# A change to a kernel

A Trainium2 kernel in raw Bass. Each change is traced through the code before it is run; then its result is given, and at the end why.

## The inputs

From the reference program:

~~~python
kernel_name = 'mk_prb_d2_jaxref_r8_22b6f9'
~~~

The reference program's inputs, by name, type and shape:

~~~text
L0_attn_x: float32 [16, 512, 128]
L0_attn_w_qkv: float32 [128, 3072]
L0_attn_w_out: float32 [1024, 128]
L0_attn_b_out: float32 [128]
L0_ffn_ln_gamma: float32 [128]
L0_ffn_ln_beta: float32 [128]
L0_ffn_fc1_q: int32 [128, 512]
L0_ffn_fc1_scales: float32 [1, 512]
L0_ffn_fc1_bias: float32 [512]
L0_ffn_fc2_q: int32 [512, 128]
L0_ffn_fc2_scales: float32 [4, 128]
L0_ffn_fc2_bias: float32 [128]
L1_attn_Wq: float32 [128, 128]
L1_attn_Wk: float32 [128, 128]
L1_attn_Wv: float32 [128, 128]
L1_attn_Wo: float32 [128, 128]
L1_attn_lambda_q1: float32 [8]
L1_attn_lambda_k1: float32 [8]
L1_attn_lambda_q2: float32 [8]
L1_attn_lambda_k2: float32 [8]
L1_attn_ln_w: float32 [16]
L1_attn_ln_b: float32 [16]
L1_ffn_ln_gamma: float32 [128]
L1_ffn_ln_beta: float32 [128]
L1_ffn_fc1_q: int32 [128, 512]
L1_ffn_fc1_scales: float32 [1, 512]
L1_ffn_fc1_bias: float32 [512]
L1_ffn_fc2_q: int32 [512, 128]
L1_ffn_fc2_scales: float32 [4, 128]
L1_ffn_fc2_bias: float32 [128]
~~~

## The kernel

This version passes the check below. Parts that the changes do not touch are left out, as marked.

~~~python
import math
from contextlib import ExitStack
import numpy as np
import concourse.bass as bass
from concourse import mybir
F32 = mybir.dt.float32
F32R = mybir.dt.float32r
BF16 = mybir.dt.bfloat16
I32 = mybir.dt.int32
ACT = mybir.ActivationFunctionType
ALU = mybir.AluOpType
AXIS = mybir.AxisListType
NB = 16
T = 512
D = 128
P = 128
NT = T // P
FF = 512
NF = FF // P
H0, DH = 16, 64
NPAIR = H0 // 2
INNER = H0 * DH
H1, DS = 8, 8
NS = 2 * H1
DV = 2 * DS
NG = 4
GS = NS // NG
LN_EPS = 1e-5
RMS_EPS = 1e-8
LAMBDA_INIT = 0.8 - 0.6 * math.exp(-0.3 * 12)
SLOPES = [2.0 ** (-0.5 * (h + 1)) for h in range(H0)]
MASKED = -3.0e38
WIDTH = [T - P * k for k in range(NT)]
OFFS = [sum(WIDTH[:k]) for k in range(NT)]
PT0 = sum(WIDTH)
ROW_KEY = 64
ROW_MAX = 96
def tables():
    half = np.arange(0, DS, 2, dtype=np.float32) / np.float32(DS)
    inv_freq = (np.float32(1.0) / np.power(np.float32(10000.0), half)).astype(np.float32)
    freqs = (np.arange(T, dtype=np.float32)[:, None] * inv_freq[None, :]).astype(np.float32)
    freqs = np.repeat(freqs, 2, axis=-1).astype(np.float64)
    sign = np.where(np.arange(DS) % 2 == 0, -1.0, 1.0)
    cos = np.cos(freqs).T
    sin = np.sin(freqs).T * sign[:, None]
    rope = np.stack([np.tile(cos, (NS, 1)), np.tile(sin, (NS, 1))], 1)
    causal = np.zeros((P, T), np.float32)
    q, k = np.arange(P)[:, None], np.arange(P)[None, :]
    causal[:, T - P:] = np.where(k > q, np.float32(MASKED), np.float32(0))
    qscale = np.zeros((P, NPAIR), np.float32)
    for p in range(NPAIR):
        for j in range(2):
            qscale[DH * j:DH * (j + 1), p] = DH ** -0.5 / SLOPES[2 * p + j]
    return {
        "t_rope": rope.astype(np.float32),
        "t_causal": causal,
        "t_causalT": np.ascontiguousarray(causal[:, T - P:].T),
        "t_qscale": qscale,
        "t_key": np.arange(T, dtype=np.float32)[None, :],
        "t_ident": np.eye(P, dtype=np.float32),
    }
NU = NS * NT
GU = GS * NT
ROWS_AT = 2
KEY_LAG = GU + 10
HEADS_AT = GU + 3
OUT_AT = GU + 8
NORM_LAG = 6
PV_AT = 1
LN_AT = NU
HT_AT = NU + 12
SPLIT_AT = NU + 5
MXB = 3
STB = 2
def l1_rows(t):
    g, r = divmod(t - ROWS_AT, GU)
    return g - 1 if r == 0 and 1 <= g <= NG else None
def l1_heads(t, at, last=NG - 1):
    g, r = divmod(t - KEY_LAG - at, GU)
    return g if r == 0 and 0 <= g < last else None
L1_STEPS = NU + KEY_LAG
ENTRY_QK = ["xnT0", "hT0", "q0", "k0"]
ENTRY_V = [f"v{n}" for n in range(2 * NT)]
ENTRY_ALL = ENTRY_QK + ENTRY_V + [f"ya{f}" for f in range(NF)] + ["fa"]
HT0_AT, QK_AT = 4, 7
V_EARLY = 3
def pj_order():
    order = []
    for s in range(NPAIR + 2):
        if 1 <= s <= NPAIR:
            order.append(f"m{s - 1}")
        if s + 1 < NPAIR:
            order += [f"q{s + 1}", f"k{s + 1}"]
        if s == NPAIR:
            order += ENTRY_QK
        if s == NPAIR + 1:
            order += ENTRY_V[:V_EARLY]
        if s >= 2 and s % 2 == 1:
            order.append(f"l{(s - 3) // 2}")
    order += ENTRY_V[V_EARLY:] + ["wo0"] + [f"ya{f}" for f in range(NF)]
    order += ["xnT1", "rq", "rqs", "rk", "rks", "vals", "fa"]
    for t in range(L1_STEPS):
        if (g := l1_rows(t)) is not None:
            order.append(f"n{g}")
        if (g := l1_heads(t, OUT_AT)) is not None:
            order.append(f"o{g}")
        if t == HT_AT:
            order.append("hT1")
    order += ["yb0", "yb1", f"o{NG - 1}", "yb2", "yb3", "oT", "fb", "wo1"]
    return order
N_PSET = 7
N_VSET = 4
N_VPREP = 19
PJ = {name: n for n, name in enumerate(pj_order())}
PJ_USES = len(PJ)
PJ_ENTRY = {name: n for n, name in enumerate(ENTRY_ALL)}
assert PJ_USES % 2 == 0
def build_program(nc, a, out):
    ctx = ExitStack()
    with ctx:
        def sb(name, shape, dt=F32):
            return ctx.enter_context(nc.sbuf_tensor(name, shape, dt))
        def ps(name):
            return ctx.enter_context(nc.psum_tensor(name, [P, T], F32))
        def sem(name):
            return ctx.enter_context(nc.semaphore(name))
        ident = sb("ident", [P, P])
        causal = sb("causal", [P, T])
        rope = sb("rope", [P, 2, T])
        qscale = sb("qscale", [P, NPAIR])
        identb = sb("identb", [P, P], BF16)
        causalb = sb("causalb", [P, P], BF16)
        ones = sb("ones", [P, 32])
        minus_half = sb("minus_half", [P, 16])
        wqkv = sb("wqkv", [P, 3 * INNER])
        wout = sb("wout", [P, NPAIR, D])
        w1 = sb("w1", [P, 2, FF])
        w2 = sb("w2", [P, 2, NF * D])
        b1 = sb("b1", [P, 2, NF])
        b1h = sb("b1h", [P, 2, NF])
        gamma = sb("gamma", [P, 2])
        beta = sb("beta", [P, 2])
        bias = sb("bias", [P, 2, D])
        w_l1 = sb("w_l1", [P, 6, D])
        lam_in = sb("lam_in", [P, 4, DS])
        lam_pr = sb("lam_pr", [P, 2, DS])
        lam_s = sb("lam_s", [P, 2])
        lam_e = sb("lam_e", [P, 2])
        lam_d = sb("lam_d", [P, 1])
        neglam = sb("neglam", [P, 1])
        lnw_in = sb("lnw_in", [P, 2, DV])
        lnw = sb("lnw", [P, 2, DV])
        x_in = sb("x_in", [P, NT, D])
        xacc = sb("xacc", [P, NT, D])
        xb = sb("xb", [P, NT, D])
        stats = sb("stats", [P, 2, NT, 6])
        mv = sb("mv", [P, 2, NT, 2])
        veps = sb("veps", [P, 2, NT])
        rstd = sb("rstd", [P, 2, NT])
        xnT = sb("xnT", [P, T])
        v0 = sb("v0", [P, NT, INNER])
        rawq = sb("rawq", [P, T])
        rawk = sb("rawk", [P, T])
        QA = sb("QA", [P, 3, 2, T], F32R)
        KA = sb("KA", [P, 3, 2, T], F32R)
        QB = sb("QB", [P, 3, 2, T], F32R)
        KB = sb("KB", [P, 3, 2, T], F32R)
        junk = sb("junk", [P, 2, T], BF16)
        mx = sb("mx", [P, 2, 16])
        mrow = sb("mrow", [16, 2, P], F32R)
        pt = sb("pt", [P, 4 * PT0])
        psums = sb("psums", [P, 4, T])
        tanh = psums[:, 0:2, :]
        xn1 = psums[:, 2, :].rearrange("p (t d) -> p t d", t=NT)
        hn1 = psums[:, 3, :].rearrange("p (t d) -> p t d", t=NT)
        xn0 = rawq[:, :].rearrange("p (t d) -> p t d", t=NT)
        hn0 = rawk[:, :].rearrange("p (t d) -> p t d", t=NT)
        hT0 = sb("hT0", [P, T])
        xnT1 = sb("xnT1", [P, T])
        hT = [hT0, xnT1]
        lsb = xnT1
        lcol = sb("lcol", [P, 16])
        rcol = sb("rcol", [P, 16])
        rbc = sb("rbc", [P, 2, T])
        big = sb("big", [P, NPAIR * T])
        keyrow = big[ROW_KEY:ROW_KEY + 1, 3 * INNER:3 * INNER + T]
        y = big[:, 0:NF * T].rearrange("p (f t) -> p f t", f=NF)
        att = big[:, :].rearrange("p (h t) -> p h t", h=NPAIR)
        rope_a, rope_b, rot, rest = (big[:, T * c:T * (c + 1)] for c in range(NF, 2 * NF))
        rbch = rbc[:, :, :].rearrange("p b t -> p (b t)").bitcast(BF16)
        parts = [[rbch[:, T * c:T * (c + 1)] for c in range(3)], [rbch[:, 3 * T:4 * T], junk[:, 0, :], junk[:, 1, :]]]
        oraw = big[:, 4 * T:6 * T].rearrange("p (b t) -> p b t", b=2)
        o1 = big[:, 6 * T:7 * T].rearrange("p (t d) -> p t d", t=NT)
        o1T = big[:, 7 * T:8 * T]
        QS = sb("QS", [P, NS, T], BF16)
        KS = sb("KS", [P, NS, T], BF16)
        nrow = sb("nrow", [16, 3, P], BF16)
        nrest = sb("nrest", [16, P])
        v1 = sb("v1", [P, NT, H1, 32])
        rinv = sb("rinv", [P, NT, GS, 1])
        onrm = sb("onrm", [P, NT, GS, DV])
        dif = sb("dif", [P, NT, 2, DV])
        sq = sb("sq", [P, NT, 2, DV])
        ms = sb("ms", [P, NT, 2, 1])
        mse = sb("mse", [P, NT, 2, 1])
        rms = sb("rms", [P, NT, 2, 1])
        od = sq
        ow = sb("ow", [P, NT, 2, DV])
        pj = [ps("pj0"), ps("pj1")]
        mxp = [ps(f"mx{n}") for n in range(MXB)]
        stp = [ps(f"st{n}") for n in range(STB)]
        op = ps("op")
        scr_r = nc.dram_tensor("scr_r", (NPAIR // 2, P, 16), F32).ap()
        scr_p = nc.dram_tensor("scr_p", (2, 3, DS, NS, T), BF16).ap()
        s_ld = sem("weights_loaded")
        s_pset = sem("pool_constants")
        s_vset = sem("vector_constants")
        s_vprep = sem("vector_prepared")
        s_aprep = sem("act_prepared")
        s_x = sem("x_loaded")
        s_lnv = sem("ln_vector_steps")
        s_lnp = sem("ln_pool_steps")
        s_pjf = [sem("pj0_full"), sem("pj1_full")]
        s_pje = [sem("pj0_free"), sem("pj1_free")]
        s_tanh = sem("tanh_done")
        s_y = sem("ffn_hidden_ready")
        s_res = sem("residual1_steps")
        s_rx = sem("residual0_steps")
        s_spa = sem("act_split")
        s_spv = sem("vector_split")
        s_mxf = sem("max_scores_ready")
        s_mxd = sem("row_max_done")
        s_mhi = sem("minus_max_high")
        s_mdma = [sem("max_rows_stored0"), sem("max_rows_stored1")]
        s_st = sem("key_scores_ready")
        s_exp = sem("exp_done")
        s_psum = sem("probs_added")
        s_psv = sem("probs_added_last_head")
        s_pv = sem("pv_done")
        s_pv1 = sem("pv1_tile_done")
        s_att = sem("attention_copied")
        s_ldma = sem("sums_spread")
        s_rc = sem("sums_inverted")
        s_rst = sem("inverse_stored")
        s_rb = sem("inverse_broadcast")
        s_nrm = sem("attention_normalised")
        s_nrmv = sem("last_pair_normalised")
        s_rot = sem("rope_steps")
        s_part = sem("parts_ready")
        s_pst = sem("parts_stored")
        s_stk = sem("stacks_filled")
        s_nth = sem("minus_max1_high")
        s_nt = sem("minus_max1_rest")
        s_nd = [sem("max1_rows_stored0"), sem("max1_rows_stored1")]
        s_or = sem("heads_copied")
        s_tl = sem("head_norm_steps")
        s_tlp = sem("head_norm_pool_steps")
        s_out = sem("result_stored")
        def pjn(name):
            n = len(ENTRY_ALL) + PJ[name]
            return n % 2, n // 2 + 1
        def entry(i, name):
            if i is None:
                return PJ_ENTRY[name] % 2, PJ_ENTRY[name] // 2 + 1
            b, u = pjn(name)
            return b, i * PB + u
        def before(i, l, n):
            if i is None:
                return 0
            return i * (2 * n) + n * (l + 1)
        def sequence(i):
            return 0 if i is None else i + 1
        PB = PJ_USES // 2
        HP = NPAIR // 2
        MXN = 8 * NPAIR + NS * NT
        L0N = 8 * NPAIR
        PSN = L0N - NT
        NSTK = 16 * 6
        stage = {}
        for n in range(4):
            stage[n] = (v0[:, n, 0:FF], v0[:, n, FF:2 * FF])
        b2_in = big[:, 4 * FF:4 * FF + 2 * D].rearrange("p (l d) -> p l d", l=2)
        bo_in = big[:, 4 * FF + 2 * D:4 * FF + 3 * D]
        causal_in = big[:, 3 * INNER + T:3 * INNER + T + P]
        loads = [
# ... lines 286 to 310 left out
        NLOAD = 16 * len(loads)
# ... lines 312 to 323 left out
            def inverse(i, g):
                sp.wait_ge(s_rc, i * HP + g + 1)
                sp.dma_start(scr_r[g], rcol[:, :]).then_inc(s_rst, 16)
                inverse_stored = sp.to_reg(i * (16 * HP) + 16 * (g + 1))
                rbc_used = sp.to_reg(i * (NPAIR - 1) + 2 * g) if g else 0
                sp.wait_ge(s_ld, NLOAD)
                sp.wait_ge(s_rst, inverse_stored)
                v = scr_r[g].rearrange("(p j c) e -> j p (c e)", p=2, j=2)
                if g:
                    sp.wait_ge(s_nrm, rbc_used)
                for j in range(2):
                    sp.dma_start(rbc[DH * j:DH * (j + 1), :, :], v[j:j + 1].broadcast_to([DH, 2, T])).then_inc(s_rb, 16)
# ... lines 336 to 394 left out
            def ln_scale(i, l, part):
                n = before(i, l, 4) + 2 * part
                mv_there = before(i, l, 24) + (8 if part == 0 else 20)
                mv_there = mv_there if i is None else pool.to_reg(mv_there)
                pool.wait_ge(s_pset, N_PSET)
                pool.wait_ge(s_lnv, mv_there)
                pool.tensor_scalar(veps[:, part, :], mv[:, part, :, 1], 1.0, LN_EPS, ALU.mult, ALU.add).then_inc(s_lnp, 1)
                pool.wait_ge(s_lnp, n + 1)
                pool.tensor_tensor(rstd[:, part, :], veps[:, part, :], minus_half[:, 0:NT], ALU.pow).then_inc(s_lnp, 1)
            def residual1(i):
                pool.wait_ge(s_lnv, before(i, 1, 24) + 12)
                pool.tensor_tensor(xacc[:, :, :], xacc[:, :, :], xn1, ALU.add).then_inc(s_res, 1)
                pool.wait_ge(s_res, i * 2 + 1)
                pool.tensor_tensor(xacc[:, :, :], xacc[:, :, :], bias[:, 1:2, :].broadcast_to([P, NT, D]), ALU.add).then_inc(s_res, 1)
            def normalise(i, p):
                pool.wait_ge(s_rb, i * (32 * HP) + 32 * (p // 2 + 1))
                pool.wait_ge(s_att, i * NPAIR + p + 1)
                pool.tensor_tensor(att[:, p, :], att[:, p, :], rbc[:, p % 2, :], ALU.mult).then_inc(s_nrm, 1)
# ... lines 413 to 458 left out
        def _(act):
# ... lines 460 to 468 left out
            def transposed(b, n, l, name):
                act.wait_ge(s_pjf[b], n)
                if name == "h":
                    act.activation(hT[l][:, :], pj[b][:, :], ACT.Identity, scale=gamma[:, l:l + 1],
                                   bias=beta[:, l:l + 1]).then_inc(s_pje[b], 1)
                else:
                    act.activation((xnT, xnT1)[l][:, :], pj[b][:, :], ACT.Copy).then_inc(s_pje[b], 1)
            def ffn_act(i, l, f):
                b, n = entry(i, f"y{'ab'[l]}{f}")
                act.wait_ge(s_pjf[b], n)
                if f >= 2:
                    act.wait_ge(s_y, before(i, l, NF) + f - 1)
                act.activation(tanh[:, f % 2, :], pj[b][:, :], ACT.Tanh, scale=0.5,
                               bias=b1h[:, l, f:f + 1]).then_inc(s_tanh, 1)
                act.activation(y[:, f, :], pj[b][:, :], ACT.Identity, bias=b1[:, l, f:f + 1]).then_inc(s_pje[b], 1)
            def values(i, lo, hi):
                for n in range(lo, hi):
                    b, m = entry(i, f"v{n}")
                    act.wait_ge(s_pjf[b], m)
                    act.activation(v0[:, n // 2, T * (n % 2):T * (n % 2 + 1)], pj[b][:, :], ACT.Copy).then_inc(s_pje[b], 1)
# ... lines 489 to 508 left out
            def split_in_loop(i, p):
                split(p, i, entry(i, f"q{p}"), entry(i, f"k{p}"), i * MXN + 8 * (p - 2) if p >= 3 else None)
            def entry_transposed(i, part):
                transposed(*entry(i, ("xnT0", "hT0")[part]), 0, "xh"[part])
            def entry_split(i):
                act.wait_ge(s_rx, 2 if i is None else i * 2 + 4)
                split(0, sequence(i), entry(i, "q0"), entry(i, "k0"), None if i is None else i * MXN + 8 * (NPAIR - 1))
            def copy_heads(i, g):
                act.wait_ge(s_pv1, i * NG * NT + NT * (g + 1))
                act.activation(oraw[:, g % 2, :], op[:, :], ACT.Copy).then_inc(s_or, 1)
# ... lines 519 to 524 left out
            with act.Fori(0, NB) as i:
                for s in range(NPAIR + 2):
# ... lines 527 to 540 left out
                    if 1 <= s <= NPAIR:
                        p = s - 1
                        for j in range(2):
# ... lines 544 to 547 left out
                            for k in range(NT):
# ... lines 549 to 551 left out
                                act.activation(pt[:, base + OFFS[k]:base + OFFS[k] + WIDTH[k]],
                                               stp[n % STB][:, c0:c0 + WIDTH[k]], ACT.Exp,
                                               scale=SLOPES[2 * p + j]).then_inc(s_exp, 1)
                                if s == NPAIR and 4 * j + k == HT0_AT:
                                    entry_transposed(i, 1)
                                if s == NPAIR and 4 * j + k == QK_AT:
                                    entry_split(i)
                    if s == NPAIR + 1:
# ... lines 560 to 602 left out
        def _(dve):
# ... lines 604 to 642 left out
            def ln_stats(i, l, part, inp):
                n = before(i, l, 24) + 12 * part
                for t in range(NT):
                    dve.bn_stats(stats[:, part, t, :], inp[:, t, :]).then_inc(s_lnv, 1)
                stats_there = n + 4 if i is None else dve.to_reg(n + 4)
                dve.wait_ge(s_vset, N_VSET)
                dve.wait_ge(s_lnv, stats_there)
                for t in range(NT):
                    dve.bn_aggr(mv[:, part, t, :], stats[:, part, t, :]).then_inc(s_lnv, 1)
            def ln_apply(i, l, part, inp, dst):
                n = before(i, l, 24) + 12 * part
                dve.wait_ge(s_lnv, n + 8)
                dve.wait_ge(s_lnp, before(i, l, 4) + 2 * part + 2)
                for t in range(NT):
                    dve.tensor_scalar(dst[:, t, :], inp[:, t, :], mv[:, part, t, 0:1], rstd[:, part, t:t + 1],
                                      ALU.subtract, ALU.mult).then_inc(s_lnv, 1)
                dve.wait_ge(s_lnv, n + 12)
            def layer_norm(i, l, part, inp, dst):
                ln_stats(i, l, part, inp)
                ln_apply(i, l, part, inp, dst)
# ... lines 663 to 675 left out
            def ffn_dve(i, l, f):
                b, n = entry(i, f"y{'ab'[l]}{f}")
                dve.wait_ge(s_tanh, before(i, l, NF) + f + 1)
                dve.wait_ge(s_pje[b], n)
                dve.scalar_tensor_tensor(out=y[:, f, :], in0=tanh[:, f % 2, :], scalar=1.0, in1=y[:, f, :],
                                         op0=ALU.add, op1=ALU.mult).then_inc(s_y, 1)
            def ffn_end(i, l, dst, src):
                b, n = entry(i, "f" + "ab"[l])
                dve.wait_ge(s_pjf[b], n)
                if l == 0:
                    dve.wait_ge(s_rx, 2 * sequence(i) + 2)
                else:
                    dve.wait_ge(s_res, i * 2 + 2)
                dve.tensor_tensor(dst[:, :, :], pj[b][:, :].rearrange("p (t d) -> p t d", t=NT), src[:, :, :],
                                  ALU.add).then_inc(s_pje[b], 1)
            def residual0(i):
                dve.tensor_tensor(x_in[:, :, :], x_in[:, :, :], xn0, ALU.add).then_inc(s_rx, 1)
                dve.wait_ge(s_rx, 2 * sequence(i) + 1)
                dve.tensor_tensor(x_in[:, :, :], x_in[:, :, :], bias[:, 0:1, :].broadcast_to([P, NT, D]), ALU.add).then_inc(s_rx, 1)
            def split_high(p, q_use, k_use, st_before):
                b = p % 3
                if st_before is not None:
                    dve.wait_ge(s_st, st_before)
                for t, raw, (bb, n) in ((QA, rawq, q_use), (KA, rawk, k_use)):
                    dve.wait_ge(s_pje[bb], n)
                    for j in range(2):
                        r = slice(DH * j, DH * (j + 1))
                        dve.tensor_copy(t[r, b, j, :], raw[r, :]).then_inc(s_spv, 1)
            def split_low(seq, p, n):
                b = p % 3
                which, j = divmod(n, 2)
                r = slice(DH * j, DH * (j + 1))
                o = slice(DH * (1 - j), DH * (2 - j))
                dve.wait_ge(s_spv, seq * L0N + 8 * p + n + 1)
                if which == 0:
                    dve.tensor_tensor(QA[o, b, j, :], rawq[r, :], QA[r, b, j, :].bitcast(F32), ALU.subtract).then_inc(s_spv, 1)
                else:
                    dve.tensor_tensor(KB[0:DH, b, j, :], rawk[r, :], KA[r, b, j, :].bitcast(F32), ALU.subtract).then_inc(s_spv, 1)
            def entry_split(i):
                split_high(0, entry(i, "q0"), entry(i, "k0"), None if i is None else i * MXN + 8 * (NPAIR - 1))
                for n in range(4):
                    split_low(sequence(i), 0, n)
            def inverse_sums(i, g):
                dve.wait_ge(s_ldma, i * (16 * HP) + 16 * (g + 1))
                if g:
                    dve.wait_ge(s_rst, i * (16 * HP) + 16 * g)
                dve.reciprocal(rcol[:, :], lcol[:, :]).then_inc(s_rc, 1)
# ... lines 723 to 738 left out
            def head_norm_b(i, g):
                n = i * 7 * NG + 7 * g
                dve.wait_ge(s_tlp, i * 2 * NG + 2 * g + 2)
                dve.tensor_tensor(od[:, :, :, :], dif[:, :, :, :], rms[:, :, :, :].broadcast_to([P, NT, 2, DV]),
                                  ALU.mult).then_inc(s_tl, 1)
                wide = lnw[:, :, :].rearrange("p (w a b) e -> p w a b e", a=1, b=1)
                dve.wait_ge(s_tl, n + 5)
                dve.tensor_tensor(ow[:, :, :, :], od[:, :, :, :], wide[:, 0].broadcast_to([P, NT, 2, DV]),
                                  ALU.mult).then_inc(s_tl, 1)
                dve.wait_ge(s_tl, n + 6)
                dve.tensor_tensor(o1[:, :, 2 * DV * g:2 * DV * (g + 1)].rearrange("p t (h e) -> p t h e", e=DV),
                                  ow[:, :, :, :], wide[:, 1].broadcast_to([P, NT, 2, DV]), ALU.add).then_inc(s_tl, 1)
# ... lines 751 to 758 left out
            with dve.Fori(0, NB) as i:
# ... lines 760 to 837 left out
                for t in range(L1_STEPS):
# ... lines 839 to 842 left out
                    if (g := l1_rows(t)) is not None:
# ... lines 844 to 851 left out
                        dve.tensor_tensor(nrow[:, 2, :], nrest[:, :], nrow[:, 1, :], ALU.subtract).then_inc(s_nt, 1)
                    if (g := l1_heads(t, OUT_AT)) is not None:
                        head_norm_a(i, g)
                    if (g := l1_heads(t, OUT_AT + NORM_LAG)) is not None:
                        head_norm_b(i, g)
                    if t < NU:
                        g, n = divmod(t, GU)
                        m = L0N + t
                        dve.wait_ge(s_mxf, i * MXN + m + 1)
# ... lines 861 to 875 left out
        def _(pe):
# ... lines 877 to 881 left out
            def bank(i, name):
                used.append(name)
                b, n = entry(i, name)
                if i is not None or PJ_ENTRY[name] >= 2:
                    pe.wait_ge(s_pje[b], n - 1)
                return pj[b], s_pjf[b]
            def transpose4(i, name, src):
                t, full = bank(i, name)
                for k in range(NT):
                    last = pe.transpose(t[:, P * k:P * (k + 1)], src(k), ident[:, :])
                last.then_inc(full, 1)
            def project(i, name, w, x, pieces):
                t, full = bank(i, name)
                for k in range(pieces):
                    c = T // pieces
                    last = pe.matmul(t[:, c * k:c * (k + 1)], w(k), x(k), start=True, stop=True)
                last.then_inc(full, 1)
            def ffn_first(i, l, f):
                if f == 0:
                    b, n = entry(i, f"hT{l}")
                    pe.wait_ge(s_pje[b], n)
                project(i, f"y{'ab'[l]}{f}", lambda k: w1[:, l, P * f:P * (f + 1)], lambda k: hT[l][:, :], 1)
            def ffn_second(i, l):
                pe.wait_ge(s_y, before(i, l, NF) + NF)
                t, full = bank(i, "f" + "ab"[l])
                for k in range(NT):
                    for f in range(NF):
                        last = pe.matmul(t[:, D * k:D * (k + 1)], y[:, f, P * k:P * (k + 1)], w2[:, l, D * f:D * (f + 1)],
                                         start=f == 0, stop=f == NF - 1)
                last.then_inc(full, 1)
            def project_qk(i, p):
                project(i, f"q{p}", lambda k: wqkv[:, P * p:P * (p + 1)], lambda k: xnT[:, :], 1)
                project(i, f"k{p}", lambda k: wqkv[:, INNER + P * p:INNER + P * (p + 1)], lambda k: xnT[:, :], 1)
# ... lines 915 to 944 left out
            def pv0(i, p):
                pe.wait_ge(s_exp, i * MXN + 8 * p + 8)
                if p >= 1:
                    pe.wait_ge(s_att, i * NPAIR + p)
                for k in range(NT):
                    for j in range(2):
                        base = (2 * (p % 2) + j) * PT0 + OFFS[k]
                        last = pe.matmul(op[DH * j:DH * (j + 1), P * k:T], v0[:, k, DH * (2 * p + j):DH * (2 * p + j + 1)],
                                         pt[:, base:base + WIDTH[k]], start=k == 0, stop=k == NT - 1)
                last.then_inc(s_pv, 1)
            def pv1(i, g, k):
                pe.wait_ge(s_exp, i * MXN + L0N + GS * (NT * g + k) + GS)
                if k == 0 and g >= 1:
                    pe.wait_ge(s_or, i * NG + g)
                for j in range(GS):
                    last = pe.matmul(op[32 * j:32 * (j + 1), :], v1[:, k, (GS * g + j) // 2, :],
                                     pt[:, (GS * (k % 2) + j) * T:(GS * (k % 2) + j + 1) * T], start=k == 0, stop=k == NT - 1)
                last.then_inc(s_pv1, 1)
            def entry_transposes(i, part):
                pe.wait_ge(s_lnv, before(i, 0, 24) + 12 * (part + 1))
                if part == 0:
                    transpose4(i, "xnT0", lambda k: xn0[:, k, :])
                else:
                    transpose4(i, "hT0", lambda k: hn0[:, k, :])
            def entry_qk(i):
                b, n = entry(i, "xnT0")
                pe.wait_ge(s_pje[b], n)
                project_qk(i, 0)
            def entry_values(i, lo, hi):
                for n in range(lo, hi):
                    project(i, f"v{n}", lambda k: xnT[:, P * (n // 2):P * (n // 2 + 1)],
                            lambda k: wqkv[:, 2 * INNER + T * (n % 2):2 * INNER + T * (n % 2 + 1)], 1)
# ... lines 977 to 984 left out
            with pe.Fori(0, NB) as i:
                used.clear()
                for s in range(NPAIR + 2):
# ... lines 988 to 997 left out
                    for n in range(8):
                        if s < NPAIR:
                            max_scores0(i, s, n)
                        if 1 <= s <= NPAIR:
                            key_scores0(i, s - 1, n)
                        if s == NPAIR and n == HT0_AT:
                            entry_transposes(i, 1)
                        if s == NPAIR and n == QK_AT:
                            entry_qk(i)
                    if s == NPAIR + 1:
# ... lines 1008 to 1041 left out
                for t in range(L1_STEPS):
                    if (g := l1_rows(t)) is not None:
                        pe.wait_ge(s_mxd, i * MXN + L0N + GU * (g + 1))
                        rows, full = bank(i, f"n{g}")
                        pe.transpose(rows[0:16, 0:P], mx[:, g % 2, 0:16], ident[:, :]).then_inc(full, 1)
                    if (g := l1_heads(t, OUT_AT)) is not None:
                        pe.wait_ge(s_or, i * NG + g + 1)
                        transpose4(i, f"o{g}", lambda k: oraw[:, g % 2, P * k:P * (k + 1)])
                    if (n := t - KEY_LAG) >= 0:
                        g, r = divmod(n, GU)
                        k, j = divmod(r, GS)
                        if r == 0:
# ... lines 1054 to 1082 left out
def kernel(**inputs):
# ... lines 1084 to 1095 left out
    for name, v in data.items():
        arrays[f"in_{name}"] = v
        a[name] = nc.dram_tensor(f"in_{name}", v.shape, mybir.dt.from_np(v.dtype), kind="ExternalInput").ap()
    out = nc.dram_tensor("out_x", (NB, T, D), F32, kind="ExternalOutput").ap()
# ... lines 1100 to 1103 left out
~~~

## The check

Each version is built for the chip and then run in the instruction-level simulator with its race detector on. The run must end, and the outputs must be finite and agree with the reference within bounds. A version can fail by a data race, a semaphore race, a deadlock, NaN or inf, wrong values, a read of memory that it has not written, or a refusal by the build. The simulator fills memory that was never written with NaN and refuses most reads of bytes that still belong to an earlier tile.

## Change 1, to the kernel above

~~~diff
--- before.py
+++ after.py
@@ -64,7 +64,7 @@
 ROWS_AT = 2
 KEY_LAG = GU + 10
 HEADS_AT = GU + 3
-OUT_AT = GU + 8
+OUT_AT = GU + 10
 NORM_LAG = 6
 PV_AT = 1
 LN_AT = NU
~~~

### Trace

1. The diff has one hunk. `OUT_AT` goes from GU + 8 to GU + 10. With GS = NS // NG = 4 and NT = 4, GU is 16, so it goes from 24 to 26. It touches `pj_order` (the `o{g}` names, banks `pj`, semaphores `s_pjf`/`s_pje`), the PE `transpose4` of `oraw`, DVE `head_norm_a` and `head_norm_b` (through `OUT_AT + NORM_LAG`), and possibly pool code that is left out. No buffer or shape changes.

2. Constants: NU = 16·4 = 64, KEY_LAG = 26, L1_STEPS = NU + KEY_LAG = 90, so the loops run t = 0 to 89. `l1_heads(t, at)` fires when t = 26 + at + 16g with g in 0..2, because `last=NG - 1` and the test is `g < last`.

3. Projection bank order: does `pj_order` still match the issue order? The rows names fire at t = 2 + 16(g+1): n0 18, n1 34, n2 50, n3 66. The `o` names fired at 50, 66, 82 and now fire at 52, 68, 84. `hT1` stands at HT_AT = 76. The old order was n2, o0, n3, o1, hT1, o2, since rows come first inside one t. The new order is the same list, with PJ_USES unchanged. The PE loop also takes rows before heads, using the same function. Bank parity and counts are unchanged, and this place closes.

4. Is `oraw` overwritten before the later transpose? `oraw[:, g % 2, :]` has two slots. PE transposes head group 0 at t = 52. The ACT loop calling `copy_heads` is left out; the visible `HEADS_AT` = 19 suggests copies near 45, 61, 77, so slot 0 is next written about 25 steps after the transpose. The transpose itself waits on `s_or` ≥ i·4 + g + 1. No printed line puts the two-step shift in conflict with that reuse.

5. `head_norm_a` on DVE fires under `l1_heads(t, OUT_AT)`: t = 52, 68, 84. All lie below 90, so all three calls remain.

6. `head_norm_b` fires under `l1_heads(t, OUT_AT + NORM_LAG)`, with at = 32: t = 58 + 16g, giving 58, 74, 90. Before the change at was 30 and the steps were 56, 72, 88. Does t = 90 occur? `for t in range(L1_STEPS)` stops at 89. The call for g = 2 is therefore never emitted. L1_STEPS does not depend on OUT_AT, so nothing widens the loop.

7. Consequence on `s_tl`. The base is `n = i * 7 * NG + 7 * g`, seven increments per group. `head_norm_b` gives three (od, ow, o1) and waits n + 5 and n + 6, so the part before it accounts for four. In iteration 0, g = 0 and 1 give 14. For g = 2, part a brings 18, and part b, which would bring 21, is missing.

8. Group 3 is excluded from `l1_heads` by `last`, so its norm comes after the loop in left-out lines. Its part b has n = 21. Its printed wait `dve.wait_ge(s_tl, n + 5)` needs 26. The count can reach at most 18 + 4 + 1 = 23 by then. Any further increments come from DVE itself, later in the same queue, so nothing can supply them. Any wait inside the left-out `head_norm_a` on its own steps (base 21) would stick earlier, with the count at 19.

9. Could the hidden tail issue group 2's part b? In the passing code it was already issued at t = 88; a second issue would have counted 24 where group 3's base is 21. The n arithmetic allows exactly one issue per group, so the tail holds only group 3.

10. Could a race or unwritten read show first? The missing calls leave `o1[:, :, 64:96]` unwritten for this iteration. Its readers, the transposes for `oT` after the loop, must follow group 3's norm. Their wait is left out, but the `s_tl` bases imply a total of 28 per iteration, which is never reached. For `ms` and `dif`, the removed `s_tlp` wait for group 2 goes with the call; group 3's part a is held by step counts based on 21 before rewriting much. Neither shows ahead of the stall on the printed lines.

11. Weighing: the bank order is unaffected, while the loss of group 2's `head_norm_b` is certain in the first iteration on every schedule. DVE is forecast to block on `s_tl`, with PE, ACT and pool then waiting behind it. A race on the norm scratch buffers is a lesser possibility. The forecast is a deadlock.

Verdict before the run: it deadlocks (chance of passing: 2 in 100).

### Result

The version deadlocked.

~~~text
DeadlockException: Deadlock detected!
simulate(): machine quiescent with 12 timeline(s) still parked — deadlock:
  Core 0: DVE waits for an instruction of its own.
  The program has branches, so an instruction said to be still to come may never run.
  Core 0: DVE is stuck at I-3272 (TensorTensor, kernel.py:730): head_norm_steps (Sem145) is 19 and must be >= 22. DVE I-3075 (Reciprocal, kernel.py:728) adds 1 on each pass of its loop, and DVE is stuck in that loop at I-3272; 24 more instructions would add to it.
  Core 0: SP is stuck at I-5029 (FusedRegOps, just before kernel.py:377): pj0_free (Sem110) is 40 and must be >= 42. ACT I-952 (Activation, kernel.py:499) adds 1 on each pass of its loop, and ACT is stuck in that loop at I-1896; 32 more instructions would add to it.
  Core 0: PE is stuck at I-4960 (Matmult, kernel.py:897): pj1_free (Sem111) is 38 and must be >= 39. DVE I-2099 (TensorScalarPtr, kernel.py:765) adds 1 on each pass of its loop, and DVE is stuck in that loop at I-3272; 32 more instructions would add to it.
  Core 0: ACT is stuck at I-1896 (RegisterAlu, just before kernel.py:481): pj1_full (Sem109) i
~~~

## Trying a fix

Steps 6 to 8 found it: DVE waits at kernel.py:730 for `head_norm_steps` (`s_tl`) >= 22, group 3's n + 1 with n = 21. It holds 19 because group 2's three increments, due at t = 90, were lost. `NORM_LAG` must let t = 89 serve them.

~~~diff
--- before.py
+++ after.py
@@ -66,5 +66,5 @@
 HEADS_AT = GU + 3
 OUT_AT = GU + 10
-NORM_LAG = 6
+NORM_LAG = 5
 PV_AT = 1
 LN_AT = NU
~~~

With `OUT_AT` kept at 26, `head_norm_b` fires at t = 57, 73 and 89, all below 90, so `s_tl` reaches 21 before group 3. No projection bank order depends on `NORM_LAG`. Each call still follows its `head_norm_a` by five steps and comes later than in the passing kernel. The remaining risk is a left-out use of either constant or an order that the first fault hid; neither is indicated by a printed line. Chance of passing: 92 in 100.

The patched version passed the check.

The run confirms the patch in the simulator; the patched version was not run on a chip. It cures the fault: `OUT_AT` = 26 stays, and all three calls are emitted. It gives up one step of the lag between `head_norm_a` and `head_norm_b`, which was six steps and is now five. "`NORM_LAG` must" is too strong: `OUT_AT` = 25 with a lag of 6 also reaches t = 89. No slack remains.

## Why change 1 failed

The rule is that the last trigger step, KEY_LAG + `OUT_AT` + `NORM_LAG` + 16·2, must stay below L1_STEPS, so `OUT_AT` + `NORM_LAG` may be at most 31. It comes from the code's loop bound and step counts. Before the change the sum was 30, which left one spare step.

A chip would be harmed too (not run): the Trainium skill's "Debugging Trainium Hangs" names an unsatisfiable semaphore wait as a cause of a kernel hang, and the code leaves this one unsatisfiable.

The trace in hindsight. The forecast of a deadlock was right, and step 6 decided it. Step 7's count of 18 holds. Step 8 named the printed n + 5 wait and also allowed for an earlier stop in `head_norm_a` "with the count at 19"; the message confirms the earlier one. That stop, and the four increments of the first part, rested on left-out lines; the four were inferred from n + 5, and 19 agrees with them. Step 4's copy times and step 10's view of the scratch buffers also leaned on unprinted lines. The message reports no race. The patched version emits group 2's call at t = 89, so it lacks the unwritten `o1[:, :, 64:96]` that step 10 names.

To carry over. When a change shifts a step offset in a software pipeline unrolled by a static loop, compute the last trigger step of every stage built on that offset, here `OUT_AT + NORM_LAG` for the last g, and compare it with the loop bound. A stage that falls past the bound vanishes together with its semaphore increments, and silently where no assert counts it, as with `head_norm_b` here.
